# Rebalanced slot schedule for the projection and finish stages, with the exponential and the row statistics split over different Vector slots

A Trainium2 kernel in raw Bass, reviewed for correctness before it was run.

## The reference

~~~python
import numpy as np
import jax
import jax.numpy as jnp
def _softmax(x, axis=-1):
    return jax.nn.softmax(x, axis=axis)
def _gelu(x):
    return jax.nn.gelu(x, approximate=True)
def _silu(x):
    return jax.nn.silu(x)
def _sigmoid(x):
    return jax.nn.sigmoid(x)
def _layernorm(x, axis=-1, eps=1e-05):
    m = jnp.mean(x, axis=axis, keepdims=True)
    v = jnp.var(x, axis=axis, keepdims=True)
    return (x - m) / jnp.sqrt(v + eps)
def _scatter_add(tgt, idx, src, axis=0):
    return tgt.at[idx].add(src)
def _segment_sum(src, seg, n):
    return jax.ops.segment_sum(src, seg, n)
kernel_name = 'mk_seq_preln_d1_jaxref_r4_5a07e1'
def setup_inputs(seed: int=0):
    np.random.seed(seed)
    _w = jnp.asarray
    def _L0_attn_setup():
        import jax, jax.numpy as jnp
        import numpy as np
        EPS = 1e-05
        def exp_map_at_origin(v, c):
            sqrt_c = jnp.sqrt(c)
            v_norm = jnp.maximum(jnp.linalg.norm(v, axis=-1, keepdims=True), EPS)
            return 1.0 / sqrt_c * jnp.tanh(sqrt_c * v_norm) * (v / v_norm)
        def log_map_at_origin(y, c):
            sqrt_c = jnp.sqrt(c)
            y_norm = jnp.maximum(jnp.linalg.norm(y, axis=-1, keepdims=True), EPS)
            y_norm_clamped = jnp.minimum(y_norm, 1.0 / sqrt_c - EPS)
            return 1.0 / sqrt_c * jnp.arctanh(sqrt_c * y_norm_clamped) * (y / y_norm)
        def poincare_distance(x, y, c):
            sqrt_c = jnp.sqrt(c)
            xns = jnp.sum(x * x, axis=-1, keepdims=True)
            yns = jnp.sum(y * y, axis=-1, keepdims=True)
            xy = jnp.einsum('bhsd,bhtd->bhst', x, y)
            xnsb = xns
            ynsb = jnp.swapaxes(yns, -2, -1)
            diff_norm_sq = xnsb - 2.0 * xy + ynsb
            denom = jnp.maximum((1.0 - c * xnsb) * (1.0 - c * ynsb), EPS)
            arg = jnp.maximum(1.0 + 2.0 * c * diff_norm_sq / denom, 1.0 + EPS)
            return 1.0 / sqrt_c * jnp.arccosh(arg)
        key = jax.random.key(seed)
        ks = jax.random.split(key, 5)
        B, S, D = (2, 256, 256)
        x = jax.random.normal(ks[0], (B, S, D), dtype=jnp.float32)
        scale = 0.02
        W_q = scale * jax.random.normal(ks[1], (D, D), dtype=jnp.float32)
        W_k = scale * jax.random.normal(ks[2], (D, D), dtype=jnp.float32)
        W_v = scale * jax.random.normal(ks[3], (D, D), dtype=jnp.float32)
        W_o = scale * jax.random.normal(ks[4], (D, D), dtype=jnp.float32)
        return {'x': x, 'W_q': W_q, 'W_k': W_k, 'W_v': W_v, 'W_o': W_o, 'log_c': jnp.zeros((), jnp.float32), 'beta': jnp.zeros((), jnp.float32), 'attention_bias': jnp.zeros((), jnp.float32)}
    _L0_attn_in = _L0_attn_setup()
    def _L0_ffn_setup():
        import jax, jax.numpy as jnp
        import numpy as np
        FEATURES = 256
        D_IN = 256
        def fp8_gemm_optimized(x, input_scale, kernel, kernel_scale):
            s_in = input_scale[0]
            s_k = kernel_scale[0]
            x_q = (x.astype(jnp.float32) / s_in).astype(jnp.float8_e4m3fn)
            k_q = (kernel.astype(jnp.float32) / s_k).astype(jnp.float8_e4m3fn)
            y = jnp.dot(x_q.astype(jnp.float32), k_q.astype(jnp.float32), preferred_element_type=jnp.float32)
            return y * (s_in * s_k)
        key = jax.random.key(seed)
        kx, kk, kb = jax.random.split(key, 3)
        x = jax.random.normal(kx, (4, 2048, D_IN), dtype=jnp.float32)
        limit = np.sqrt(6.0 / (D_IN + FEATURES)).astype(np.float32)
        kernel = jax.random.uniform(kk, (D_IN, FEATURES), dtype=jnp.float32, minval=-limit, maxval=limit).astype(jnp.bfloat16)
        input_scale = jnp.ones((1,), dtype=jnp.float32)
        kernel_scale = jnp.ones((1,), dtype=jnp.float32)
        bias = jnp.zeros((FEATURES,), dtype=jnp.bfloat16)
        return {'x': x, 'kernel': kernel, 'input_scale': input_scale, 'kernel_scale': kernel_scale, 'bias': bias}
    _L0_ffn_in = _L0_ffn_setup()
    _d = {'L0_attn_x': _L0_attn_in['x'], 'L0_attn_W_q': _L0_attn_in['W_q'], 'L0_attn_W_k': _L0_attn_in['W_k'], 'L0_attn_W_v': _L0_attn_in['W_v'], 'L0_attn_W_o': _L0_attn_in['W_o'], 'L0_attn_log_c': _L0_attn_in['log_c'], 'L0_attn_beta': _L0_attn_in['beta'], 'L0_attn_attention_bias': _L0_attn_in['attention_bias'], 'L0_ffn_kernel': _L0_ffn_in['kernel'], 'L0_ffn_input_scale': _L0_ffn_in['input_scale'], 'L0_ffn_kernel_scale': _L0_ffn_in['kernel_scale'], 'L0_ffn_bias': _L0_ffn_in['bias']}
    _x0 = _d['L0_attn_x']
    _d['L0_attn_x'] = jax.random.normal(jax.random.fold_in(jax.random.key(seed), 1), (8, 1024, 256), dtype=_x0.dtype)
    del _x0
    return _d
def reference(L0_attn_x, L0_attn_W_q, L0_attn_W_k, L0_attn_W_v, L0_attn_W_o, L0_attn_log_c, L0_attn_beta, L0_attn_attention_bias, L0_ffn_kernel, L0_ffn_input_scale, L0_ffn_kernel_scale, L0_ffn_bias):
    def _L0_attn_ref(x, W_q, W_k, W_v, W_o, log_c, beta, attention_bias):
        import jax, jax.numpy as jnp
        import numpy as np
        EPS = 1e-05
        def exp_map_at_origin(v, c):
            sqrt_c = jnp.sqrt(c)
            v_norm = jnp.maximum(jnp.linalg.norm(v, axis=-1, keepdims=True), EPS)
            return 1.0 / sqrt_c * jnp.tanh(sqrt_c * v_norm) * (v / v_norm)
        def log_map_at_origin(y, c):
            sqrt_c = jnp.sqrt(c)
            y_norm = jnp.maximum(jnp.linalg.norm(y, axis=-1, keepdims=True), EPS)
            y_norm_clamped = jnp.minimum(y_norm, 1.0 / sqrt_c - EPS)
            return 1.0 / sqrt_c * jnp.arctanh(sqrt_c * y_norm_clamped) * (y / y_norm)
        def poincare_distance(x, y, c):
            sqrt_c = jnp.sqrt(c)
            xns = jnp.sum(x * x, axis=-1, keepdims=True)
            yns = jnp.sum(y * y, axis=-1, keepdims=True)
            xy = jnp.einsum('bhsd,bhtd->bhst', x, y)
            xnsb = xns
            ynsb = jnp.swapaxes(yns, -2, -1)
            diff_norm_sq = xnsb - 2.0 * xy + ynsb
            denom = jnp.maximum((1.0 - c * xnsb) * (1.0 - c * ynsb), EPS)
            arg = jnp.maximum(1.0 + 2.0 * c * diff_norm_sq / denom, 1.0 + EPS)
            return 1.0 / sqrt_c * jnp.arccosh(arg)
        B, S, D = x.shape
        H = 16
        dh = D // H
        c = jax.nn.softplus(log_c)
        beta_pos = jax.nn.softplus(beta)
        def split_heads(t):
            return jnp.transpose(t.reshape(B, S, H, dh), (0, 2, 1, 3))
        q_t = split_heads(x @ W_q.T)
        k_t = split_heads(x @ W_k.T)
        v_t = split_heads(x @ W_v.T)
        q_h = exp_map_at_origin(q_t, c)
        k_h = exp_map_at_origin(k_t, c)
        v_h = exp_map_at_origin(v_t, c)
        dist = poincare_distance(q_h, k_h, c)
        scores = -beta_pos * dist - attention_bias
        weights = jax.nn.softmax(scores, axis=-1)
        v_tan = log_map_at_origin(v_h, c)
        out_tan = jnp.einsum('bhst,bhtd->bhsd', weights, v_tan)
        out_hyp = exp_map_at_origin(out_tan, c)
        out_heads_tan = log_map_at_origin(out_hyp, c)
        concat = jnp.transpose(out_heads_tan, (0, 2, 1, 3)).reshape(B, S, D)
        return concat @ W_o.T
    def _L0_ffn_ref(x, kernel, input_scale, kernel_scale, bias):
        import jax, jax.numpy as jnp
        import numpy as np
        FEATURES = 256
        D_IN = 256
        def fp8_gemm_optimized(x, input_scale, kernel, kernel_scale):
            s_in = input_scale[0]
            s_k = kernel_scale[0]
            x_q = (x.astype(jnp.float32) / s_in).astype(jnp.float8_e4m3fn)
            k_q = (kernel.astype(jnp.float32) / s_k).astype(jnp.float8_e4m3fn)
            y = jnp.dot(x_q.astype(jnp.float32), k_q.astype(jnp.float32), preferred_element_type=jnp.float32)
            return y * (s_in * s_k)
        dtype = jnp.bfloat16
        x = x.astype(dtype)
        orig_shape = x.shape
        x2 = x.reshape(-1, x.shape[-1])
        y = fp8_gemm_optimized(x2, input_scale, kernel, kernel_scale)
        y = y.astype(dtype) + bias
        return y.reshape(orig_shape[:-1] + (FEATURES,))
    x = L0_attn_x
    x = x + _L0_attn_ref(_layernorm(x, axis=-1), L0_attn_W_q, L0_attn_W_k, L0_attn_W_v, L0_attn_W_o, L0_attn_log_c, L0_attn_beta, L0_attn_attention_bias)
    x = x + _L0_ffn_ref(_layernorm(x, axis=-1), L0_ffn_kernel, L0_ffn_input_scale, L0_ffn_kernel_scale, L0_ffn_bias)
    return x
_drawn_inputs = setup_inputs
def setup_inputs(seed=0):
    import zlib
    import numpy as np
    out = dict(_drawn_inputs(seed))
    spreads = {'L0_ffn_bias': (0.0, 0.1)}
    factors = {'L0_attn_W_q': 8.0, 'L0_attn_W_k': 8.0, 'L0_attn_W_v': 6.168, 'L0_attn_W_o': 6.331}
    for name, (base, spread) in spreads.items():
        noise = np.random.default_rng([zlib.crc32(name.encode()), seed]).standard_normal(out[name].shape)
        drawn = base * np.exp(spread * noise) if base else spread * noise
        out[name] = jnp.asarray(drawn.astype(out[name].dtype))
    for name, factor in factors.items():
        out[name] = (out[name] * factor).astype(out[name].dtype)
    return out
~~~

## The kernel before

This version passed the check below.

Parts that the change does not touch are left out, as marked.

~~~python
import math
from contextlib import ExitStack
import concourse.bass as bass
from concourse import mybir
ALU = mybir.AluOpType
ACT = mybir.ActivationFunctionType
AX = mybir.AxisListType
F32 = mybir.dt.float32
BF16 = mybir.dt.bfloat16
I32 = mybir.dt.int32
P = 128
ACT_SET = "natural_log_exp_and_others"
EPS = 1e-5
U_EXACT = 500.0
A_FLOOR = 1e-8
THETA_MAX = 14.4
EXPONENT_MAX = 60.0
B, S, D = 8, 1024, 256
H, DH = 16, 16
HG, HPG = 4, 4
GT = 4
GTOK = GT * P
NG = B * S // GTOK
KT = S // P
RD = 18
RU = 19
HB = 32
NS = 16
VW = DH + NS
PW = 2 * DH + NS
STEPS = HG * KT
N = NG * STEPS
UNIT = 4
RING = 4
FLT_MAX = 3.4028234e38
BOTH = 2
EARLY = 4
PROJECT_SLOTS = 37
FINISH_SLOTS = 35
PROJECT_USES = {("X", 0): (4, BOTH), ("X", 1): (5, BOTH),
                ("M", 0): (7, BOTH), ("M", 1): (8, BOTH), ("M", 2): (10, BOTH), ("M", 3): (11, BOTH),
                ("M", 4): (12, BOTH), ("M", 5): (15, BOTH), ("M", 6): (16, BOTH), ("M", 7): (17, BOTH),
                ("R", 0): (26, BOTH), ("R", 1): (27, BOTH), ("R", 2): (28, BOTH), ("A", 0): (28, 1),
                ("R", 3): (29, BOTH), ("R", 4): (30, 1), ("R", 5): (31, BOTH), ("A", 1): (31, 1),
                ("R", 6): (32, BOTH), ("R", 7): (33, BOTH)}
TOLD = 12
FINISH_USES = {("T", 0): (9, BOTH), ("T", 1): (14, BOTH), ("W", 0): (15, BOTH), ("W", 1): (16, BOTH),
               ("W", 2): (17, BOTH), ("W", 3): (19, BOTH),
               ("Q", 0): (30, BOTH), ("Y", 0): (31, 0), ("Y", 1): (31, 1)}
BARE = (5,)
SHORT_SLOTS = {10: (10, 11, 12, 13), 11: (14,), 12: (15,), 13: (16,), 14: (17, 18), 15: (19,), 16: (20, 21), 17: (22,),
               18: (23,), 19: (24,), 20: (25,), 21: (26, 27), 22: (28, 29, 30), 23: (31, 32), 24: (33,), 25: (34,),
               26: (), 27: (), 28: (), 29: (), 30: (), 31: ()}
SUM_STEPS = 10
FIRST_USES = {("A", 0): (2, 0), ("R", 4): (2, 0), ("A", 1): (2, 0), ("R", 5): (3, BOTH), ("R", 6): (6, BOTH),
              ("R", 7): (14, BOTH), ("R", 0): (17, BOTH), ("R", 1): (19, BOTH), ("R", 2): (20, BOTH),
              ("R", 3): (21, BOTH)}
SECOND_USES = dict(PROJECT_USES)
SECOND_USES.update({("M", 2): (9, BOTH), ("M", 4): (12, BOTH), ("M", 5): (13, BOTH), ("M", 6): (15, BOTH), ("M", 7): (16, BOTH),
                    ("R", 0): (26, 1), ("R", 1): (27, 0), ("A", 0): (27, 1), ("R", 2): (28, 0), ("R", 3): (28, 1),
                    ("R", 4): (29, BOTH), ("R", 5): (30, 0), ("A", 1): (30, 1), ("R", 6): (31, 0), ("R", 7): (31, 1)})
FIRST_FILLS = ([("X", 0, 0, 6), ("X", 0, 1, 7)] + [("M", 0, i, (2, 3, 4, 5, 6, 7, 2, 3)[i]) for i in range(8)]
               + [("X", 1, 0, 4), ("X", 1, 1, 5)] + [("M", 1, i, (6, 7, 2, 3, 4, 5, 6, 7)[i]) for i in range(8)]
               + [("R", 0, 4, 4), ("R", 0, 0, 5)]
               + [("R", 0, i, bank) for i, bank in ((5, 6), (1, 7), (6, 6), (2, 7), (7, 6), (3, 7))])
FIRST_PLACE = {(kind, n, i): j for j, (kind, n, i, bank) in enumerate(FIRST_FILLS)}
class Shared:
    pass
class Steps:
    def __init__(self, eng, sem, start):
        self.eng, self.sem, self.start, self.n = eng, sem, start, 0
    def __call__(self, ins):
        ins.then_inc(self.sem, 1)
        self.n += 1
        self.eng.wait_ge(self.sem, self.start + self.n)
    def mark(self, ins):
        ins.then_inc(self.sem, 1)
        self.n += 1
    def settle(self):
        self.eng.wait_ge(self.sem, self.start + self.n)
def quantise_e4m3fn(v, steps, values, spare, spare2, out):
    steps(v.tensor_scalar(spare.bitcast(I32), values.bitcast(I32), 0x7F800000, None, ALU.bitwise_and))
    steps(v.tensor_scalar(spare, spare, 2.0 ** -6, 1.5 * 2.0 ** 20, ALU.max, ALU.mult))
    steps(v.tensor_tensor(spare2, values, spare, ALU.add))
    steps(v.tensor_tensor(out, spare2, spare, ALU.subtract))
def hold(eng, passed):
    eng.sem_inc(passed, 1)
def _sb(nc, ctx, name, shape, dt=F32):
    return ctx.enter_context(nc.sbuf_tensor(name, shape, dt))
def _sem(nc, ctx, name):
    return ctx.enter_context(nc.semaphore(name))
def setup_stage(nc, ctx, g, scratch, kraw, kval, ktmp, ktmp2):
# ... lines 93 to 110 left out
    def pool_first(pool):
        step = Steps(pool, g_steps, 0)
        step.mark(pool.memset(g.ident[:, :], 0.0))
        step.mark(pool.memset(g.ident_b[:, :], 0.0))
        step.mark(pool.memset(g.sel[:, :], 0.0))
        pool.memset(ones_r, 1.0).then_inc(consts, 1)
        pool.memset(ones_rb, 1.0).then_inc(consts, 1)
# ... lines 118 to 154 left out
    def vector(v):
        step = Steps(v, v_steps, 0)
        v.wait_ge(sc_ps, 2)
        step(v.tensor_copy(t[:, 0:5], g.ps[:, 0, 0:5]))
        step.mark(v.tensor_copy(g.bias_b[:, :], g.ps[:, 1, 0:D]))
        step(v.tensor_scalar(t[:, 20:22], t[:, 0:2], -1.0, None, ALU.mult))
        v.tensor_tensor(t[:, 6:8], t[:, 0:2], t[:, 20:22], ALU.min).then_inc(to_act, 1)
        step(v.tensor_scalar(t[:, 22:24], t[:, 0:2], 0.0, None, ALU.max))
        v.wait_ge(to_dve, 2)
        v.tensor_tensor(g.sc[:, 0:2], t[:, 22:24], t[:, 10:12], ALU.add).then_inc(to_act, 1)
# ... lines 165 to 198 left out
    p = Shared()
    p.sync, p.sync_kernel, p.pool_first, p.tensor, p.scalar_weights = sync, sync_kernel, pool_first, tensor, scalar_weights
    p.scalar_constants, p.vector, p.vector_kernel = scalar_constants, vector, vector_kernel
    p.await_constants, p.await_eab, p.await_weights = await_constants, await_eab, await_weights
    return p
SEED = 1597463007.0
ROUND = 1.5 * 2.0 ** 23
POWER = tuple((-math.log(2.0)) ** k / math.factorial(k) for k in (7, 6, 5, 4, 3, 2, 1))
def root_guess(v, step, x, y):
    step(v.tensor_scalar(y.bitcast(I32), x.bitcast(I32), -0.5, SEED, ALU.mult, ALU.add))
def exponential_first(v, step, x, scale, t, r):
    step(v.tensor_scalar(t, x, scale, -126.0, ALU.mult, ALU.max))
    step(v.tensor_scalar(r, t, ROUND, None, ALU.add))
    step(v.scalar_tensor_tensor(t, r, ROUND, t, ALU.subtract, ALU.subtract))
def exponential_second(v, step, t, r, p):
    step.mark(v.tensor_scalar(r.bitcast(I32), r, ROUND - 127.0, 2.0 ** 23, ALU.subtract, ALU.mult))
    step(v.tensor_scalar(p, t, POWER[0], POWER[1], ALU.mult, ALU.add))
    step(v.tensor_tensor(p, p, t, ALU.mult))
    for c in POWER[2:]:
        step(v.scalar_tensor_tensor(p, p, c, t, ALU.add, ALU.mult))
    step(v.scalar_tensor_tensor(p, p, 1.0, r, ALU.add, ALU.mult))
def newton(v, step, x, y, t, times):
    for _ in range(times):
        step(v.tensor_tensor(t, y, y, ALU.mult))
        step(v.scalar_tensor_tensor(t, t, -0.5, x, ALU.mult, ALU.mult))
        step(v.scalar_tensor_tensor(y, t, 1.5, y, ALU.add, ALU.mult))
class Uses:
    def __init__(self):
        self.place = {}
    def add(self, key):
        self.place[key] = len(self.place)
    def before(self, key):
        return self.place[key]
    def after(self, key):
        return self.place[key] + 1
def at(table, slot, half):
    return [key for key, where in table.items() if where == (slot, half) or (half, where) == (1, (slot, BOTH))]
def begun(table, slot):
    return [key for key, where in table.items() if where == (slot, BOTH)]
def halves(part, items):
    items = list(items)
    return items if part is None else items[:len(items) // 2] if part == 0 else items[len(items) // 2:]
def project_stage(nc, ctx, g, a, uses):
# ... lines 242 to 248 left out
    sqr = sb("sqr", [P, 3 * D])
    ss, y, y2 = (sb(n, [P, GT, 3 * H]) for n in ("ss", "y", "y2"))
    nrm, e, rp, tn, tt, f, a4 = (sb(n, [P, GT, 2 * H]) for n in ("nrm", "e", "rp", "tn", "tt", "f", "a4"))
    vg = sb("vg", [P, GT, H])
    rows = sb("rows", [P, 2, GT, H, HB])
    amax = sb("amax", [P, 2 * H])
    amax_r = sb("amax_r", [2 * H, 1])
    amx = sb("amx", [1, 2, 2 * H])
    prod = sb("prod", [1, 3, H])
    (x_in, xn_rdy, n_rdy, e_rdy, v_rdy, rows_rdy, amax_rdy, amax_r_rdy, d_steps, o_steps) = (
        _sem(nc, ctx, "pr_" + n) for n in (
            "x_in", "xn", "n", "e", "v_rdy", "rows", "amax", "amax_r", "v_steps", "open_steps"))
    (x1_in, p_filled, p_copied, a_filled, squared, reduced, p_steps, zeroed, g_steps) = (
        _sem(nc, ctx, "pr_" + n) for n in (
            "x1_in", "p_filled", "p_copied", "a_filled", "squared", "reduced", "p_steps", "zeroed", "g_steps"))
    qkv1 = a.k_T[:, 1].rearrange("p g s -> p (g s)")[:, 0:GT * 3 * D].rearrange("p (t h d) -> p t h d", t=GT, d=DH)
    def x_of(n):
        return a.x1 if n == 1 else xt
    def qkv_of(n):
        return qkv1 if n == 1 else qkv
    def squares(t):
        return a.q_T[:, 1 + t // 2].rearrange("p g s -> p (g s)")[:, (t % 2) * GTOK * 2:(t % 2) * GTOK * 2 + 3 * D]
    OWN = {0: 9, 1: 10, 9: 2, 12: 2, 16: 2, 18: 3, 19: 4, 20: 3, 21: 7, 22: 9, 23: 6, 24: 5, 25: 4}
    PER = sum(OWN.values())
    def pool_zero(pool, setup):
        step = Steps(pool, zeroed, 0)
        pool.wait_ge(xn_rdy, 1)
        step(pool.memset(rows[:, :, :, :, DH:], 0.0))
        step(pool.memset(a.vals[:, :, :, :, DH:VW], 0.0))
        step(pool.memset(rows[:, 0, :, :, 16:17], 1.0))
        step(pool.memset(rows[:, 1, :, :, 17:18], -1.0))
        setup.await_eab(pool)
        for kt in range(KT):
            for half in range(2):
                ones = a.vals[half * 64:half * 64 + 64, :, kt, :, DH + 2 * kt + half]
                step(pool.tensor_scalar(ones, ones, g.EAB[half * 64:half * 64 + 64], None, ALU.add))
        assert step.n == ZEROED
    ZEROED = 4 + NS
    def sync(sp, n, k):
        if k == 6 and n + 1 < NG:
            sp.wait_ge(a.b7_filled, uses.after(("X", n, 1)))
            sp.dma_start(xt[:, :, :], g.x_g[n + 1]).then_inc(x_in, 16)
# ... lines 291 to 313 left out
    def fill(pe, n, key, bank, part=None):
# ... lines 315 to 329 left out
        elif i == 0:
            pe.wait_ge(amax_rdy, n + 1)
            ins = pe.transpose(bank[0:2 * H, 0:P], amax[:, :], g.ident[:, :])
        else:
            pe.wait_ge(amax_r_rdy, n + 1)
            ins = pe.transpose(bank[0:1, 0:2 * H], amax_r[:, :], g.ident[0:2 * H, 0:2 * H])
        return ins
    def tensor(pe, n, key, part=None):
        kind, i = key
        if part != 1:
            if uses.before((kind, n, i)):
                pe.wait_ge(a.b7_copied, uses.before((kind, n, i)))
            else:
                pe.wait_ge(p_copied, len(FIRST_FILLS))
            if kind == "X" and i == 0:
                pe.wait_ge(xn_rdy, n + 1)
            if kind == "R" and i % HG == 0:
                pe.wait_ge(rows_rdy, 2 * n + (1 + i // HG if n >= 2 else 2 - i // HG))
        ins = fill(pe, n, key, g.ps[:, 7, :], part)
        if part != 0:
            ins.then_inc(a.b7_filled, 1)
    def first_tensor(pe, j):
# ... lines 352 to 355 left out
        if emptied:
            pe.wait_ge(p_copied, max(emptied))
        if kind == "X":
            pe.wait_ge(xn_rdy, n + 1)
# ... lines 360 to 388 left out
    def copy(v, n, key):
# ... lines 390 to 403 left out
        elif kind == "R":
            qk, hg = i // HG, i % HG
            if i == 0 and n >= 3:
                v.wait_ge(a.pv_done, STEPS * (n - 2))
                v.wait_ge(a.stored, 64 * n)
# ... lines 409 to 412 left out
        elif i == 0:
            v.tensor_reduce(amax_r[:, :], bank[0:2 * H, 0:P], AX.X, ALU.max).then_inc(amax_r_rdy, 1)
            if n:
                v.wait_ge(amax_r_rdy, n + 1)
                v.sem_inc(a.b7_copied, 1)
        else:
# ... lines 419 to 423 left out
            for j, (uq, uk) in enumerate(pairs):
                step.mark(v.tensor_tensor(prod[:, j, :], amx[:, uq, 0:H], amx[:, uk, H:], ALU.mult))
            step.settle()
            for j, (uq, uk) in enumerate(pairs):
                step.mark(v.tensor_reduce(prod[:, j, 0:HG], prod[:, j, :].rearrange("p (g h) -> p g h", g=HG), AX.X,
                                          ALU.max))
            step.settle()
            for j, (uq, uk) in enumerate(pairs):
                o = ((2 * b + uq) * 2 + uk) * HG
                step.mark(v.tensor_scalar(a.opens[:, o:o + HG], prod[:, j, 0:HG], EPS, None, ALU.is_gt))
            step.settle()
            assert step.n == (4 if u == 0 else 10)
            v.sem_inc(a.open_rdy, 1)
    def scalar(act, n, k):
        if k == 22:
            act.wait_ge(n_rdy, n + 1)
            act.activation(e[:, :, :], nrm[:, :, :], ACT.Exp, scale=g.M2SC).then_inc(e_rdy, 1)
    def first_vector(v, n, step):
        for t in range(GT):
            v.wait_ge(squared, GT * n + t + 1)
            v.tensor_reduce(ss[:, t, :], squares(t).rearrange("p (h d) -> p h d", d=DH), AX.X, ALU.add).then_inc(
                reduced, 1)
        v.wait_ge(reduced, GT * n + GT)
        step(v.tensor_scalar(ss[:, :, :], ss[:, :, :], EPS * EPS, None, ALU.max))
        for k in (19, 20, 21, 35):
            if k == 35 and n == 0:
                v.wait_ge(zeroed, ZEROED)
            vector(v, n, k, step)
        vector(v, n, 23, step)
        vector(v, n, 24, step)
        if n == 1:
            v.wait_ge(p_filled, len(FIRST_FILLS))
        vector(v, n, 25, step)
        scale_rows(v, n, (1, 0) if n == 0 else (1,))
    def scale_rows(v, n, which):
        for qk in which:
            v.tensor_tensor(rows[:, qk, :, :, 0:DH], qkv_of(n)[:, :, qk * H:(qk + 1) * H, :],
                            f[:, :, qk * H:(qk + 1) * H].unsqueeze(3).broadcast_to([P, GT, H, DH]),
                            ALU.mult).then_inc(rows_rdy, 1)
    def vector(v, n, k, first=None):
        b, u = n // 2, n % 2
        step = first or Steps(v, d_steps, PER * (n - 2) + sum(count for slot, count in OWN.items() if slot < k))
        xt, qkv = x_of(n), qkv_of(n)
        yqk, ssqk = y[:, :, 0:2 * H], ss[:, :, 0:2 * H]
        if k == 0:
            if n == 1:
                v.wait_ge(x1_in, 16)
            else:
                v.wait_ge(x_in, 16 * max(n, 1))
            for t in range(GT):
                step.mark(v.bn_stats(stats[:, t, :], xt[:, t, :]))
            step.settle()
            for t in range(GT):
                step.mark(v.bn_aggr(mv[:, t, :], stats[:, t, :]))
            step.settle()
            step(v.tensor_scalar(veps[:, :], mv[:, :, 1], EPS, None, ALU.add))
        if k == 1:
            root_guess(v, step, veps[:, :], rstd[:, :])
            newton(v, step, veps[:, :], rstd[:, :], rtmp[:, :], 3)
        if k == 2:
            for t in range(GT):
                ins = v.tensor_scalar(xt[:, t, :], xt[:, t, :], mv[:, t, 0:1], rstd[:, t:t + 1],
                                      ALU.subtract, ALU.mult)
            ins.then_inc(xn_rdy, 1)
        if k in (9, 12, 16, 18):
            t = {9: 0, 12: 1, 16: 2, 18: 3}[k]
            v.wait_ge(a.b7_copied, uses.after(("M", n, 2 * t + 1)))
            src = qkv[:, t].rearrange("p h d -> p (h d)")
            step(v.tensor_tensor(sqr[:, :], src, src, ALU.mult))
            step(v.tensor_reduce(ss[:, t, :], sqr[:, :].rearrange("p (h d) -> p h d", d=DH), AX.X, ALU.add))
            if t == GT - 1:
                step(v.tensor_scalar(ss[:, :, :], ss[:, :, :], EPS * EPS, None, ALU.max))
        if k == 19:
            root_guess(v, step, ss[:, :, :], y[:, :, :])
            newton(v, step, ss[:, :, :], y[:, :, :], y2[:, :, :], 1)
        if k == 20:
            newton(v, step, ss[:, :, :], y[:, :, :], y2[:, :, :], 1)
        if k == 21:
            newton(v, step, ss[:, :, :], y[:, :, :], y2[:, :, :], 1)
            if first:
                v.tensor_tensor(nrm[:, :, :], ssqk, yqk, ALU.mult).then_inc(n_rdy, 1)
            else:
                step(v.tensor_tensor(nrm[:, :, :], ssqk, yqk, ALU.mult))
                exponential_first(v, step, nrm[:, :, :], g.M2SL, rp[:, :, :], tt[:, :, :])
        if k == 22 and not first:
            exponential_second(v, step, rp[:, :, :], tt[:, :, :], e[:, :, :])
        if k == (31 if n == 2 else 35):
            step = first or Steps(v, g_steps, 2 * (n - 2))
            step(v.tensor_scalar(vg[:, :, :], y[:, :, 2 * H:], g.ZS, 1.0, ALU.mult, ALU.min))
            step(v.tensor_scalar(vg[:, :, :], vg[:, :, :], g.EAB, None, ALU.mult))
            if b >= 2:
                v.wait_ge(a.pv_done, 2 * STEPS * (b - 1))
                v.wait_ge(a.stored, 64 * n)
            for odd in range(2):
                v.tensor_tensor(a.vals[:, b % 2, u * GT:(u + 1) * GT, :, VW * odd:VW * odd + DH],
                                qkv[:, :, 2 * H + odd::2, :],
                                vg[:, :, odd::2].unsqueeze(3).broadcast_to([P, GT, H // 2, DH]),
                                ALU.mult).then_inc(v_rdy, 1)
        if k == 23:
            if first:
                v.wait_ge(e_rdy, n + 1)
            step(v.tensor_scalar(rp[:, :, :], e[:, :, :], 1.0, None, ALU.add))
            step(v.reciprocal(rp[:, :, :], rp[:, :, :]))
            step.mark(v.tensor_scalar(tn[:, :, :], e[:, :, :], -1.0, 1.0, ALU.mult, ALU.add))
            step(v.tensor_tensor(a4[:, :, :], e[:, :, :], rp[:, :, :], ALU.mult))
            step.mark(v.tensor_tensor(tn[:, :, :], tn[:, :, :], rp[:, :, :], ALU.mult))
            step(v.tensor_tensor(a4[:, :, :], a4[:, :, :], rp[:, :, :], ALU.mult))
        if k == 24:
            step.mark(v.tensor_tensor(tt[:, :, :], tn[:, :, :], tn[:, :, :], ALU.mult))
            step.mark(v.tensor_tensor(f[:, :, 0:H], tn[:, :, 0:H], yqk[:, :, 0:H], ALU.mult))
            step.mark(v.scalar_tensor_tensor(f[:, :, H:], tn[:, :, H:], 2.0, yqk[:, :, H:], ALU.mult, ALU.mult))
            step(v.tensor_scalar(a4[:, :, :], a4[:, :, :], 4.0, A_FLOOR, ALU.mult, ALU.max))
            step(v.reciprocal(rp[:, :, :], a4[:, :, :]))
        if k == 25:
            if n >= 4:
                v.wait_ge(a.stored, 64 * n)
            step.mark(v.tensor_copy(rows[:, 0, :, :, 17], tt[:, :, 0:H]))
            step.mark(v.tensor_copy(rows[:, 0, :, :, 18], rp[:, :, 0:H]))
            step.mark(v.tensor_copy(a.rk[:, b % 2, :, u * GT:(u + 1) * GT], rp[:, :, H:].rearrange("p t h -> p h t")))
            step.mark(v.tensor_scalar(rows[:, 1, :, :, 16], tt[:, :, H:], -1.0, None, ALU.mult))
            v.tensor_reduce(amax[:, :], a4[:, :, :].rearrange("p t h -> p h t"), AX.X, ALU.max).then_inc(amax_rdy, 1)
            if n >= 2:
                scale_rows(v, n, (0,))
        if k == 26:
            scale_rows(v, n, (1,))
        assert first or k in (31, 35) or step.n == OWN.get(k, 0), (k, step.n)
    p = Shared()
    p.pool_zero, p.sync, p.tensor, p.copy, p.scalar, p.vector = pool_zero, sync, tensor, copy, scalar, vector
    p.first_sync, p.first_tensor, p.first_largest, p.await_largest = first_sync, first_tensor, first_largest, await_largest
    p.first_scalar, p.first_vector, p.p_steps, p.scale_rows = first_scalar, first_vector, p_steps, scale_rows
    p.v_rdy, p.p_copied = v_rdy, p_copied
    return p
def finish_stage(nc, ctx, g, prefix, on, b7_filled, b7_copied, uses):
    def sb(name, shape, dt=F32):
        return _sb(nc, ctx, prefix + name, shape, dt)
    xt = sb("xt", [P, GT, D])
    sq = sb("osq", [P, GT, H, DH])
    ss, y, y2 = (sb("o" + n, [P, GT, H]) for n in ("ss", "y", "y2"))
    ocT = sb("ocT", [P, 2, GTOK])
    x1 = sb("x1", [P, GT, D])
    stats, mv = sb("stats", [P, GT, 6]), sb("mv", [P, GT, 2])
    veps, rstd, rtmp, rmax = (sb(n, [P, GT]) for n in ("veps", "rstd", "rtmp", "rmax"))
# ... lines 566 to 573 left out
    OWN = {3: 1, 4: 2, 6: 11, 15: 1, 16: 1, 17: 1, 19: 1, 20: 5, 22: 10, 23: 4, 24: 2, 25: 2, 27: 2, 33: 1}
    PER = sum(OWN.values())
    def sync(sp, n, k):
        if k == 2:
            if n >= 1:
                sp.wait_ge(steps_v, PER * (n - 1) + sum(count for slot, count in OWN.items() if slot <= 27))
            sp.dma_start(xt[:, :, :], g.x_g[n]).then_inc(f_in, 16)
        if k == 34:
            sp.wait_ge(res_rdy, n + 1)
            sp.dma_start(g.out_g[n], x1[:, :, :]).then_inc(res_out, 16)
    def tensor(pe, n, key, part=None):
        kind, i = key
        bank = g.ps[:, 7, :]
        if part != 1:
            if uses.before((kind, n, i)):
                pe.wait_ge(b7_copied, uses.before((kind, n, i)))
            if kind == "T" and i == 0:
                pe.wait_ge(oc_rdy, n + 1)
            if kind == "Q":
# ... lines 593 to 632 left out
    def vector(v, n, k, on_rdy=None):
        step = Steps(v, steps_v, PER * n + sum(count for slot, count in OWN.items() if slot < k))
        if k == 3:
            if on_rdy is not None:
                v.wait_ge(*on_rdy)
            step(v.tensor_tensor(sq[:, :, :, :], on[:, :, :, :], on[:, :, :, :], ALU.mult))
        if k == 4:
            step(v.tensor_reduce(ss[:, :, :], sq[:, :, :, :], AX.X, ALU.add))
            step(v.tensor_scalar(ss[:, :, :], ss[:, :, :], EPS * EPS, None, ALU.max))
        if k == 6:
            root_guess(v, step, ss[:, :, :], y[:, :, :])
            newton(v, step, ss[:, :, :], y[:, :, :], y2[:, :, :], 3)
            step(v.tensor_scalar(y[:, :, :], y[:, :, :], g.ZS, 1.0, ALU.mult, ALU.min))
        if k == 7:
# ... lines 647 to 650 left out
        if k in (15, 16, 17, 19):
            t = {15: 0, 16: 1, 17: 2, 19: 3}[k]
            v.wait_ge(b7_copied, uses.after(("W", n, t)))
            step.mark(v.bn_stats(stats[:, t, :], x1[:, t, :]))
        if k == 20:
            step.settle()
            for t in range(GT):
                step.mark(v.bn_aggr(mv[:, t, :], stats[:, t, :]))
            step.settle()
            step(v.tensor_scalar(veps[:, :], mv[:, :, 1], EPS, None, ALU.add))
        if k == 22:
            root_guess(v, step, veps[:, :], rstd[:, :])
            newton(v, step, veps[:, :], rstd[:, :], rtmp[:, :], 3)
        if k == 23:
            for t in range(GT):
                step.mark(v.tensor_scalar(xb[:, t, :], x1[:, t, :], mv[:, t, 0:1], rstd[:, t:t + 1],
                                          ALU.subtract, ALU.mult))
            step.settle()
# ... lines 669 to 671 left out
        if k == 25:
            step(v.tensor_scalar(sp1, sp1, 2.0 ** -6, 1.5 * 2.0 ** 20, ALU.max, ALU.mult))
            step(v.tensor_tensor(sp2, vf, sp1, ALU.add))
        if k == 26:
            v.tensor_tensor(xq[:, :, :].rearrange("p t d -> p (t d)"), sp2, sp1, ALU.subtract).then_inc(xq_rdy, 1)
        if k == 27:
            step(v.tensor_reduce(rmax[:, :], xt[:, :, :], AX.X, ALU.max, apply_absolute_value=True))
            step(v.tensor_scalar(rmax[:, :], rmax[:, :], FLT_MAX / 464.001, 0.0, ALU.mult, ALU.mult))
        if k == 33:
# ... lines 681 to 686 left out
            ins.then_inc(res_rdy, 1)
        assert step.n == OWN.get(k, 0), (k, step.n)
    (l_steps, l_scaled, l_filled, l_act, l_vec) = (
        _sem(nc, ctx, prefix + "last_" + n) for n in ("steps", "scaled", "filled", "act", "vec"))
    LAST_OWN = {27: 1, 28: 2, 29: 7, 30: 4}
    LAST = NG - 1
# ... lines 693 to 698 left out
    def last_heads(v, step, hs, pieces):
# ... lines 700 to 702 left out
        if 28 in pieces:
            step(v.tensor_reduce(ss[:, :, hs], sq[:, :, hs, :], AX.X, ALU.add))
            step(v.tensor_scalar(ss[:, :, hs], ss[:, :, hs], EPS * EPS, None, ALU.max))
        if 29 in pieces:
            root_guess(v, step, ss[:, :, hs], y[:, :, hs])
            newton(v, step, ss[:, :, hs], y[:, :, hs], y2[:, :, hs], 2)
        if 30 in pieces:
            newton(v, step, ss[:, :, hs], y[:, :, hs], y2[:, :, hs], 1)
            step(v.tensor_scalar(y[:, :, hs], y[:, :, hs], g.ZS, 1.0, ALU.mult, ALU.min))
        if 31 in pieces:
# ... lines 713 to 768 left out
    def last_vector(v, largest_weight, general_flag):
# ... lines 770 to 776 left out
        for t in range(GT):
            v.wait_ge(l_filled, 3 + t)
            step(v.tensor_tensor(x1[:, t, :], xt[:, t, :], g.ps[:, 2 + t, 0:D], ALU.add))
            step.mark(v.bn_stats(stats[:, t, :], x1[:, t, :]))
        step.settle()
        for t in range(GT):
            step.mark(v.bn_aggr(mv[:, t, :], stats[:, t, :]))
        step.settle()
        step(v.tensor_scalar(veps[:, :], mv[:, :, 1], EPS, None, ALU.add))
        root_guess(v, step, veps[:, :], rstd[:, :])
        newton(v, step, veps[:, :], rstd[:, :], rtmp[:, :], 3)
        for t in range(GT):
            step.mark(v.tensor_scalar(xb[:, t, :], x1[:, t, :], mv[:, t, 0:1], rstd[:, t:t + 1],
                                      ALU.subtract, ALU.mult))
        step.settle()
        step(v.tensor_scalar(vf, xb[:, :, :].rearrange("p t d -> p (t d)"), g.INV_SIN, None, ALU.mult))
        step(v.tensor_scalar(sp1.bitcast(I32), vf.bitcast(I32), 0x7F800000, None, ALU.bitwise_and))
        step(v.tensor_scalar(sp1, sp1, 2.0 ** -6, 1.5 * 2.0 ** 20, ALU.max, ALU.mult))
        step(v.tensor_tensor(sp2, vf, sp1, ALU.add))
        v.tensor_tensor(xq[:, :, :].rearrange("p t d -> p (t d)"), sp2, sp1, ALU.subtract).then_inc(xq_rdy, 1)
        step(v.tensor_reduce(rmax[:, :], xt[:, :, :], AX.X, ALU.max, apply_absolute_value=True))
        step(v.tensor_scalar(rmax[:, :], rmax[:, :], FLT_MAX / 464.001, 0.0, ALU.mult, ALU.mult))
        general_flag()
# ... lines 800 to 816 left out
def emit_layer(nc, g):
    with ExitStack() as ctx:
# ... lines 819 to 827 left out
        U = sb("U", [P, RING, HPG, GTOK])
# ... lines 829 to 841 left out
        LAST = NG - 1
        def in_step(G, s, half):
            found = []
            if s % KT == SUM_STEPS % KT and half == 0:
                x = HG * G + (s - SUM_STEPS) // KT
                if 0 <= x < NG * HG and G < NG:
                    found.append(("S", x // HG, x % HG))
            found += [(kind, n, i) for n, k in finished(G, s) for kind, i in at(FINISH_USES, k, half)]
            found += [(kind, n, i) for n, k in projected(G, s) for kind, i in at(project_uses(n), k, half)]
            if G == 0:
                found += [(kind, 1, i) for kind, i in at(FIRST_USES, s, half)]
            return found
        def projected(G, s):
            slots = [(2, k) for k in ([], [], [0, 1], [2, 3])[s]] if G == 0 and s < 4 else [(2, STEPS * G + s)]
            slots += [(n, STEPS * (G + 2 - n) + s + EARLY) for n in range(3, NG)]
            return [(n, k) for n, k in slots if 0 <= k < PROJECT_SLOTS]
        def project_uses(n):
            return SECOND_USES if n == 2 else PROJECT_USES
        def finished(G, s):
            slots = [(n, STEPS * (G - 1 - n) + s) for n in range(LAST - 1)]
            slots += [(LAST - 1, k) for k in SHORT_SLOTS.get(s, (s,)) if G == LAST]
            return [(n, k) for n, k in slots if 0 <= k < FINISH_SLOTS]
        uses = Uses()
# ... lines 865 to 877 left out
        QUERY_STEP, KERNEL_STEP = 3, 12
# ... lines 879 to 889 left out
        def flags_of(n):
            G, hg, kt = split(n)
            return max(G, 2 * (G // 2) + kt // UNIT) + 1
        def await_flag(eng, name):
            eng.wait_ge(max_steps, 5)
            g.needed[name] = eng.value_load(g.flag[0:1, 0:1], min_val=0, max_val=2 * P)
        g.needed = {}
        with nc.Block() as block:
            @block.sync
            def _(sp):
# ... lines 900 to 916 left out
                for n in range(N):
                    G, s = n // STEPS, n % STEPS
                    if n % KT == UNIT and n + KT < N:
                        load_rq(n // KT + 1)
                    if n == 21:
# ... lines 922 to 935 left out
            def _(pe):
# ... lines 937 to 941 left out
                def distances(n, second):
# ... lines 943 to 945 left out
                    b, pair = G // 2, banks(n)[second]
                    if not second:
                        turned(G, hg)
                        turned(2 * b + kt // 4, HG + hg)
                    if second and n >= 1:
                        pe.wait_ge(freed, n)
                    if not second and n >= 2:
                        pe.wait_ge(freed, n - 1)
                    for i in range(2):
# ... lines 955 to 959 left out
                def values(n):
# ... lines 961 to 964 left out
                    if n == 0:
                        pe.wait_ge(project.p_copied, FIRST_PLACE["R", 0, 7] + 1)
                    if kt == 0 and n >= KT:
                        pe.wait_ge(ot_done, n // KT)
                    for h in range(HPG):
# ... lines 970 to 979 left out
                def use(kind, n, i, part=None):
                    if kind == "S":
                        turn_sums(n, i)
                    elif (kind, i) in FINISH_USES:
                        finish.tensor(pe, n, (kind, i), part)
                    else:
# ... lines 986 to 1005 left out
                for n in range(N):
# ... lines 1007 to 1011 left out
                    both = [(kind, m, i) for m, k in projected(G, s) for kind, i in begun(project_uses(m), k)]
                    both += [(kind, m, i) for m, k in finished(G, s) for kind, i in begun(FINISH_USES, k)]
                    if G == 0:
                        both += [(kind, 1, i) for kind, i in begun(FIRST_USES, s)]
# ... lines 1016 to 1019 left out
                    for key in both:
                        use(*key, 0)
                    unused = n > 2 and s not in BARE and not in_step(G, s, 0) + in_step(G, s, 1)
                    if unused:
                        keep_busy(first_use[n])
# ... lines 1025 to 1042 left out
            def _(act):
                act.preload_act_table_set(ACT_SET)
                exponent = act.alloc_register("exponent")
                def first_copies(kinds, n, numbers):
                    for j, (kind, m, i, bank) in enumerate(FIRST_FILLS):
                        if kind in kinds and m == n and i in numbers:
                            project.first_scalar(act, j)
                def other_copies():
# ... lines 1051 to 1065 left out
                def unit(n0, is_open):
                    if is_open and n0:
                        power(n0 - 1, freed, ln_open)
                    if is_open and n0 == 0:
                        other_copies()
                        project.scalar(act, 1, 22)
# ... lines 1072 to 1110 left out
            def _(v):
# ... lines 1112 to 1200 left out
                def largest_weight():
                    v.wait_ge(past_rdy, 1)
                    v.tensor_scalar(red[:, 1:2], g.NEGB, -EXPONENT_MAX / THETA_MAX, None, ALU.is_lt).then_inc(max_steps, 1)
                    v.tensor_reduce(red[:, 0:1], cm[:, :], AX.X, ALU.max).then_inc(max_steps, 1)
                    v.wait_ge(max_steps, 2)
                    v.tensor_scalar(red[:, 0:1], red[:, 0:1], past[:, :], None, ALU.is_gt).then_inc(max_steps, 1)
# ... lines 1207 to 1244 left out
def emit_general(nc, g):
    with ExitStack() as ctx:
# ... lines 1247 to 1252 left out
        X, Z, T = sb("X", [P, S]), sb("Z", [P, S]), sb("T", [P, S])
        WT = sb("WT", [P, KT, P])
# ... lines 1255 to 1258 left out
        GIN = 16 * 4
# ... lines 1260 to 1277 left out
        with nc.Block() as block:
# ... lines 1279 to 1335 left out
            def _(v):
# ... lines 1337 to 1342 left out
                def body(b, hg, c, odd, t, n):
# ... lines 1344 to 1354 left out
                    step(v.tensor_scalar(X[:, :], T[:, :], -2.0, 1.0, ALU.mult, ALU.add))
                    v.tensor_scalar(X[:, :], X[:, :], 1.0 + EPS, None, ALU.max).then_inc(v_rdy, 1)
                    v.wait_ge(v_rdy, 8 * n + 3)
                    step(v.tensor_scalar(T[:, :], X[:, :], -1.0, None, ALU.add))
# ... lines 1359 to 1372 left out
def layer_kernel(nc, x, W_q, W_k, W_v, W_o, log_c, beta, attention_bias, ffn_w, input_scale, kernel_scale,
# ... lines 1374 to 1380 left out
    g.q_d = nc.dram_tensor("q_scratch", [B, P, HG, S], F32, kind="Internal").ap()
    g.k_d = nc.dram_tensor("k_scratch", [B, P, HG, S], F32, kind="Internal").ap()
    g.v_d = nc.dram_tensor("v_scratch", [B, P, KT, H // 2 * PW], F32, kind="Internal").ap()
    g.rk_d = nc.dram_tensor("rk_scratch", [B, P, H, KT], F32, kind="Internal").ap()
    g.o_d = nc.dram_tensor("o_scratch", [B, KT, P, D], F32, kind="Internal").ap()
    with ExitStack() as root:
        def sb(name, shape, dt=F32):
            return root.enter_context(nc.sbuf_tensor(name, shape, dt))
# ... lines 1389 to 1396 left out
        g.ps = root.enter_context(nc.psum_tensor("ps", [P, 8, 512], F32))
# ... lines 1398 to 1402 left out
_INS = ["L0_attn_x", "L0_attn_W_q", "L0_attn_W_k", "L0_attn_W_v", "L0_attn_W_o", "L0_attn_log_c", "L0_attn_beta",
        "L0_attn_attention_bias", "L0_ffn_kernel", "L0_ffn_input_scale", "L0_ffn_kernel_scale", "L0_ffn_bias"]
def kernel(**inputs):
# ... lines 1406 to 1410 left out
    for name in _INS:
# ... lines 1412 to 1415 left out
        args.append(nc.dram_tensor(f"in_{name}_dram", a.shape, mybir.dt.from_np(a.dtype), kind="ExternalInput").ap())
    shape = inputs["L0_attn_x"].shape
    args.append(nc.dram_tensor("out_0_dram", shape, F32, kind="ExternalOutput").ap())
# ... lines 1419 to 1422 left out
~~~

## The change

The change moves bank-7 uses and Vector work between the 32 steps of each group, so that the projections of the next tiles and the finish of the previous ones fill the steps more evenly. The `M` matmuls move earlier, `T 0` moves next to `T 1`, and the Newton iterations, exponential, reciprocal and row statistics are regrouped under slots 18 to 25. The polynomial is cut in two with `exponential_last`, and the maximum over `a4` is taken earlier, so that the `A 0` transpose can come before the `R` ones. The prologue's `first_vector` and the `OWN` counts are adapted to the new slot numbers.

~~~diff
--- before.py
+++ after.py
@@ -37,29 +37,30 @@
 EARLY = 4
 PROJECT_SLOTS = 37
 FINISH_SLOTS = 35
 PROJECT_USES = {("X", 0): (4, BOTH), ("X", 1): (5, BOTH),
-                ("M", 0): (7, BOTH), ("M", 1): (8, BOTH), ("M", 2): (10, BOTH), ("M", 3): (11, BOTH),
-                ("M", 4): (12, BOTH), ("M", 5): (15, BOTH), ("M", 6): (16, BOTH), ("M", 7): (17, BOTH),
-                ("R", 0): (26, BOTH), ("R", 1): (27, BOTH), ("R", 2): (28, BOTH), ("A", 0): (28, 1),
-                ("R", 3): (29, BOTH), ("R", 4): (30, 1), ("R", 5): (31, BOTH), ("A", 1): (31, 1),
+                ("M", 0): (7, BOTH), ("M", 1): (8, BOTH), ("M", 2): (9, BOTH), ("M", 3): (11, BOTH),
+                ("M", 4): (12, BOTH), ("M", 5): (13, BOTH), ("M", 6): (15, BOTH), ("M", 7): (16, BOTH),
+                ("A", 0): (24, 1), ("R", 0): (25, BOTH), ("R", 1): (26, BOTH), ("R", 2): (27, BOTH),
+                ("R", 3): (28, BOTH), ("R", 4): (29, BOTH), ("R", 5): (31, 0), ("A", 1): (31, 1),
                 ("R", 6): (32, BOTH), ("R", 7): (33, BOTH)}
 TOLD = 12
-FINISH_USES = {("T", 0): (9, BOTH), ("T", 1): (14, BOTH), ("W", 0): (15, BOTH), ("W", 1): (16, BOTH),
+FINISH_USES = {("T", 0): (13, BOTH), ("T", 1): (14, BOTH), ("W", 0): (15, BOTH), ("W", 1): (16, BOTH),
                ("W", 2): (17, BOTH), ("W", 3): (19, BOTH),
                ("Q", 0): (30, BOTH), ("Y", 0): (31, 0), ("Y", 1): (31, 1)}
-BARE = (5,)
-SHORT_SLOTS = {10: (10, 11, 12, 13), 11: (14,), 12: (15,), 13: (16,), 14: (17, 18), 15: (19,), 16: (20, 21), 17: (22,),
+BARE = (6,)
+SHORT_SLOTS = {8: (8, 9, 10, 11, 12), 9: (13,), 10: (), 11: (14,), 12: (15,), 13: (16,), 14: (17, 18), 15: (19,), 16: (20, 21),
+               17: (22,),
                18: (23,), 19: (24,), 20: (25,), 21: (26, 27), 22: (28, 29, 30), 23: (31, 32), 24: (33,), 25: (34,),
                26: (), 27: (), 28: (), 29: (), 30: (), 31: ()}
 SUM_STEPS = 10
 FIRST_USES = {("A", 0): (2, 0), ("R", 4): (2, 0), ("A", 1): (2, 0), ("R", 5): (3, BOTH), ("R", 6): (6, BOTH),
               ("R", 7): (14, BOTH), ("R", 0): (17, BOTH), ("R", 1): (19, BOTH), ("R", 2): (20, BOTH),
               ("R", 3): (21, BOTH)}
 SECOND_USES = dict(PROJECT_USES)
-SECOND_USES.update({("M", 2): (9, BOTH), ("M", 4): (12, BOTH), ("M", 5): (13, BOTH), ("M", 6): (15, BOTH), ("M", 7): (16, BOTH),
-                    ("R", 0): (26, 1), ("R", 1): (27, 0), ("A", 0): (27, 1), ("R", 2): (28, 0), ("R", 3): (28, 1),
-                    ("R", 4): (29, BOTH), ("R", 5): (30, 0), ("A", 1): (30, 1), ("R", 6): (31, 0), ("R", 7): (31, 1)})
+SECOND_USES.update({("M", 2): (9, BOTH), ("M", 3): (11, BOTH),
+                    ("R", 0): (25, BOTH), ("R", 1): (27, 0), ("R", 2): (27, 1), ("R", 3): (28, 0), ("R", 4): (28, 1),
+                    ("R", 5): (29, BOTH), ("R", 6): (30, 0), ("A", 1): (30, 1), ("R", 7): (31, BOTH)})
 FIRST_FILLS = ([("X", 0, 0, 6), ("X", 0, 1, 7)] + [("M", 0, i, (2, 3, 4, 5, 6, 7, 2, 3)[i]) for i in range(8)]
                + [("X", 1, 0, 4), ("X", 1, 1, 5)] + [("M", 1, i, (6, 7, 2, 3, 4, 5, 6, 7)[i]) for i in range(8)]
                + [("R", 0, 4, 4), ("R", 0, 0, 5)]
                + [("R", 0, i, bank) for i, bank in ((5, 6), (1, 7), (6, 6), (2, 7), (7, 6), (3, 7))])
@@ -213,9 +214,11 @@
 def exponential_second(v, step, t, r, p):
     step.mark(v.tensor_scalar(r.bitcast(I32), r, ROUND - 127.0, 2.0 ** 23, ALU.subtract, ALU.mult))
     step(v.tensor_scalar(p, t, POWER[0], POWER[1], ALU.mult, ALU.add))
     step(v.tensor_tensor(p, p, t, ALU.mult))
-    for c in POWER[2:]:
+    step(v.scalar_tensor_tensor(p, p, POWER[2], t, ALU.add, ALU.mult))
+def exponential_last(v, step, t, r, p):
+    for c in POWER[3:]:
         step(v.scalar_tensor_tensor(p, p, c, t, ALU.add, ALU.mult))
     step(v.scalar_tensor_tensor(p, p, 1.0, r, ALU.add, ALU.mult))
 def newton(v, step, x, y, t, times):
     for _ in range(times):
@@ -267,9 +270,9 @@
     def qkv_of(n):
         return qkv1 if n == 1 else qkv
     def squares(t):
         return a.q_T[:, 1 + t // 2].rearrange("p g s -> p (g s)")[:, (t % 2) * GTOK * 2:(t % 2) * GTOK * 2 + 3 * D]
-    OWN = {0: 9, 1: 10, 9: 2, 12: 2, 16: 2, 18: 3, 19: 4, 20: 3, 21: 7, 22: 9, 23: 6, 24: 5, 25: 4}
+    OWN = {0: 9, 1: 10, 9: 2, 12: 2, 15: 2, 17: 3, 18: 7, 19: 7, 20: 4, 21: 7, 22: 4, 23: 5, 24: 4}
     PER = sum(OWN.values())
     def pool_zero(pool, setup):
         step = Steps(pool, zeroed, 0)
         pool.wait_ge(xn_rdy, 1)
@@ -444,9 +447,9 @@
             v.tensor_reduce(ss[:, t, :], squares(t).rearrange("p (h d) -> p h d", d=DH), AX.X, ALU.add).then_inc(
                 reduced, 1)
         v.wait_ge(reduced, GT * n + GT)
         step(v.tensor_scalar(ss[:, :, :], ss[:, :, :], EPS * EPS, None, ALU.max))
-        for k in (19, 20, 21, 35):
+        for k in (18, 19, 35):
             if k == 35 and n == 0:
                 v.wait_ge(zeroed, ZEROED)
             vector(v, n, k, step)
         vector(v, n, 23, step)
@@ -484,29 +487,27 @@
             for t in range(GT):
                 ins = v.tensor_scalar(xt[:, t, :], xt[:, t, :], mv[:, t, 0:1], rstd[:, t:t + 1],
                                       ALU.subtract, ALU.mult)
             ins.then_inc(xn_rdy, 1)
-        if k in (9, 12, 16, 18):
-            t = {9: 0, 12: 1, 16: 2, 18: 3}[k]
+        if k in (9, 12, 15, 17):
+            t = {9: 0, 12: 1, 15: 2, 17: 3}[k]
             v.wait_ge(a.b7_copied, uses.after(("M", n, 2 * t + 1)))
             src = qkv[:, t].rearrange("p h d -> p (h d)")
             step(v.tensor_tensor(sqr[:, :], src, src, ALU.mult))
             step(v.tensor_reduce(ss[:, t, :], sqr[:, :].rearrange("p (h d) -> p h d", d=DH), AX.X, ALU.add))
             if t == GT - 1:
                 step(v.tensor_scalar(ss[:, :, :], ss[:, :, :], EPS * EPS, None, ALU.max))
+        if k == 18:
+            root_guess(v, step, ss[:, :, :], y[:, :, :])
+            newton(v, step, ss[:, :, :], y[:, :, :], y2[:, :, :], 2)
         if k == 19:
-            root_guess(v, step, ss[:, :, :], y[:, :, :])
-            newton(v, step, ss[:, :, :], y[:, :, :], y2[:, :, :], 1)
-        if k == 20:
-            newton(v, step, ss[:, :, :], y[:, :, :], y2[:, :, :], 1)
-        if k == 21:
             newton(v, step, ss[:, :, :], y[:, :, :], y2[:, :, :], 1)
             if first:
                 v.tensor_tensor(nrm[:, :, :], ssqk, yqk, ALU.mult).then_inc(n_rdy, 1)
             else:
                 step(v.tensor_tensor(nrm[:, :, :], ssqk, yqk, ALU.mult))
                 exponential_first(v, step, nrm[:, :, :], g.M2SL, rp[:, :, :], tt[:, :, :])
-        if k == 22 and not first:
+        if k == 20:
             exponential_second(v, step, rp[:, :, :], tt[:, :, :], e[:, :, :])
         if k == (31 if n == 2 else 35):
             step = first or Steps(v, g_steps, 2 * (n - 2))
             step(v.tensor_scalar(vg[:, :, :], y[:, :, 2 * H:], g.ZS, 1.0, ALU.mult, ALU.min))
@@ -518,34 +519,37 @@
                 v.tensor_tensor(a.vals[:, b % 2, u * GT:(u + 1) * GT, :, VW * odd:VW * odd + DH],
                                 qkv[:, :, 2 * H + odd::2, :],
                                 vg[:, :, odd::2].unsqueeze(3).broadcast_to([P, GT, H // 2, DH]),
                                 ALU.mult).then_inc(v_rdy, 1)
-        if k == 23:
+        if k == 21:
             if first:
                 v.wait_ge(e_rdy, n + 1)
+            else:
+                exponential_last(v, step, rp[:, :, :], tt[:, :, :], e[:, :, :])
             step(v.tensor_scalar(rp[:, :, :], e[:, :, :], 1.0, None, ALU.add))
             step(v.reciprocal(rp[:, :, :], rp[:, :, :]))
+        if k == 22:
             step.mark(v.tensor_scalar(tn[:, :, :], e[:, :, :], -1.0, 1.0, ALU.mult, ALU.add))
             step(v.tensor_tensor(a4[:, :, :], e[:, :, :], rp[:, :, :], ALU.mult))
             step.mark(v.tensor_tensor(tn[:, :, :], tn[:, :, :], rp[:, :, :], ALU.mult))
             step(v.tensor_tensor(a4[:, :, :], a4[:, :, :], rp[:, :, :], ALU.mult))
-        if k == 24:
+        if k == 23:
+            step.mark(v.tensor_scalar(a4[:, :, :], a4[:, :, :], 4.0, A_FLOOR, ALU.mult, ALU.max))
             step.mark(v.tensor_tensor(tt[:, :, :], tn[:, :, :], tn[:, :, :], ALU.mult))
             step.mark(v.tensor_tensor(f[:, :, 0:H], tn[:, :, 0:H], yqk[:, :, 0:H], ALU.mult))
-            step.mark(v.scalar_tensor_tensor(f[:, :, H:], tn[:, :, H:], 2.0, yqk[:, :, H:], ALU.mult, ALU.mult))
-            step(v.tensor_scalar(a4[:, :, :], a4[:, :, :], 4.0, A_FLOOR, ALU.mult, ALU.max))
+            step(v.scalar_tensor_tensor(f[:, :, H:], tn[:, :, H:], 2.0, yqk[:, :, H:], ALU.mult, ALU.mult))
+            v.tensor_reduce(amax[:, :], a4[:, :, :].rearrange("p t h -> p h t"), AX.X, ALU.max).then_inc(amax_rdy, 1)
             step(v.reciprocal(rp[:, :, :], a4[:, :, :]))
-        if k == 25:
+        if k == 24:
             if n >= 4:
                 v.wait_ge(a.stored, 64 * n)
             step.mark(v.tensor_copy(rows[:, 0, :, :, 17], tt[:, :, 0:H]))
             step.mark(v.tensor_copy(rows[:, 0, :, :, 18], rp[:, :, 0:H]))
             step.mark(v.tensor_copy(a.rk[:, b % 2, :, u * GT:(u + 1) * GT], rp[:, :, H:].rearrange("p t h -> p h t")))
             step.mark(v.tensor_scalar(rows[:, 1, :, :, 16], tt[:, :, H:], -1.0, None, ALU.mult))
-            v.tensor_reduce(amax[:, :], a4[:, :, :].rearrange("p t h -> p h t"), AX.X, ALU.max).then_inc(amax_rdy, 1)
             if n >= 2:
                 scale_rows(v, n, (0,))
-        if k == 26:
+        if k == 25:
             scale_rows(v, n, (1,))
         assert first or k in (31, 35) or step.n == OWN.get(k, 0), (k, step.n)
     p = Shared()
     p.pool_zero, p.sync, p.tensor, p.copy, p.scalar, p.vector = pool_zero, sync, tensor, copy, scalar, vector
~~~

## The check

The check is the build for the chip, then a run in the instruction-level simulator with its race detector on. The run must end, and the outputs must be finite and agree with the reference within bounds. The ways it can end:

A. it passes
B. a data race: two accesses to the same memory (SBUF, PSUM or DRAM) that nothing orders, a PSUM bank conflict among them
C. a semaphore race: a wait that different increments can meet, or an increment or clear that is not ordered with a wait and can change what the wait sees
D. deadlock or hang: instructions wait on each other for ever, whether the build finds the cycle, the simulator stops, or the run times out
E. NaN or inf turns up in an output or on the way
F. wrong values: finite, but they differ from the reference by more than the check allows
G. a read of memory that was never written or still holds another tile's data, or an access out of bounds
H. the build refuses the kernel: no space, an operand or instruction that the hardware rules do not allow, or a check of the builder such as low-precision accumulation
I. the chip stops the program with an error

## The review, before the run

**Prologue, tiles 0 and 1 (least trust).** `first_vector` does not go through the slot tables. It calls `vector` with literal slot numbers. The loop becomes `for k in (18, 19, 35)`, but the lines after it are unchanged: `vector(v, n, 23, step)`, `vector(v, n, 24, step)`, the `p_filled` wait for n == 1, `vector(v, n, 25, step)`, then `scale_rows(...)`.

The bodies behind those numbers have moved down:
- Old 23 (the `e_rdy` wait, `rp`, `tn`, `a4`) is now split over 21 and 22.
- Old 24 is now 23, old 25 is now 24 and old 26 is now 25.

`first_vector` therefore never runs 21 or 22, and `projected` only yields n >= 2, so nothing else runs them for tiles 0 and 1.

For n = 0, after slot 35, the first Vector instruction of slot 23 is `tensor_scalar(a4, a4, 4.0, A_FLOOR, ALU.mult, ALU.max)`. Nothing has written `a4`. The next is `tt = tn * tn`, with `tn` unwritten, and then `f` from `tn`. These are plain `sb(...)` tensors. `pool_zero` clears only `rows` and the padding of `a.vals`, and the visible aliases (`qkv1`, `squares`) use `k_T` and `q_T`. Unwritten SBUF is NaN in the simulator. Even if `max` swallowed the NaN in `a4`, `tt` and `f` would be NaN, and they flow into `rows`, the distances and the softmax.

**Later damage from the same mismatch.**
- With `first`, slot 25 now runs `scale_rows(v, n, (1,))`, and the explicit `scale_rows` repeats it. Tile 0 raises `rows_rdy` by 3 instead of 2. PE's wait of 1 for tile 0's first K-row transpose can pass while the second scaling rewrites `rows[:, 1]`.
- The n == 1 wait on `p_filled` now follows the writes to `rows[:, 0, :, :, 17]` and 18, which are in slot 24. PE may still be transposing tile 0's rows.
- The `e_rdy` wait is skipped, so that wait no longer orders ACT's read of `nrm` for tile 0 before the write for tile 1.

The first two are race candidates, but they come after the first read of `a4` and `tn`.

**Counts for n >= 2.**
- Slot 18 has 1 + 6 = 7 steps.
- Slot 19 has 3 + 1 + 3 = 7.
- Slot 20 has 4.
- Slot 21 has 5 + 2 = 7.
- Slots 22, 23 and 24 have 4, 5 and 4.
- These match `OWN`, and `PER` stays 66. The assert excuses calls with `first`, so the build does not see the prologue error.

**Exponential split.** `exponential_second` now ends with `POWER[2]`. `exponential_last` takes the other four coefficients and the final scale. The product is unchanged, and `rp` and `tt` are not touched between slots 20 and 21.

**Slot 23 order for n >= 2.** The `step` on the second half of `f` settles the marked `a4` write before `tensor_reduce(amax)` and the reciprocal read it. Safe.

**Bank 7, steady state.** With `EARLY = 4`, projection uses fall on steps 0, 1, 3, 4, 5, 7, 8, 9, 11, 12, 20–25 and 27–29. Finish uses fall on 13–17, 19, 30 and 31, and sums on half 0 of 2, 10, 18 and 26. They do not collide. `BARE = (6,)` is an unused step.

**Tile 2 and the last group.** For tile 2, `A 0` at (24, 1) follows slot 23's `amax_rdy`, and R 0 to R 7 run from 25 to 31 without meeting `FIRST_USES` (last at 21). `SHORT_SLOTS` covers 8 to 13 at steps 8 and 9 and leaves step 10 for the sum. No cycle found.

**PSUM, shapes, dtypes.** Nothing visible changes in bank shapes or operand types.

The only doubt is how the fault is reported: as a NaN, as an unwritten read, or as one of the races if NaN is not checked on the way.

Chances: A 3%, B 13%, C 2%, D 2%, E 50%, F 3%, G 25%, H 2%, I 0%.

Forecast: E

## The result

The version read memory that it had not written, or went out of bounds.

~~~text
RuntimeError: Attempt to read data for sbuf tensor a4 (id: 47) accessed memory that's uninitialized
~~~

## The repair

A later version passed the same check. Against the failing version:

~~~diff
--- before.py
+++ after.py
@@ -446,23 +446,23 @@
             v.wait_ge(squared, GT * n + t + 1)
             v.tensor_reduce(ss[:, t, :], squares(t).rearrange("p (h d) -> p h d", d=DH), AX.X, ALU.add).then_inc(
                 reduced, 1)
         v.wait_ge(reduced, GT * n + GT)
         step(v.tensor_scalar(ss[:, :, :], ss[:, :, :], EPS * EPS, None, ALU.max))
         for k in (18, 19, 35):
             if k == 35 and n == 0:
                 v.wait_ge(zeroed, ZEROED)
             vector(v, n, k, step)
-        vector(v, n, 23, step)
-        vector(v, n, 24, step)
+        for k in (21, 22, 23):
+            vector(v, n, k, step)
         if n == 1:
             v.wait_ge(p_filled, len(FIRST_FILLS))
-        vector(v, n, 25, step)
+        vector(v, n, 24, step)
         scale_rows(v, n, (1, 0) if n == 0 else (1,))
     def scale_rows(v, n, which):
         for qk in which:
             v.tensor_tensor(rows[:, qk, :, :, 0:DH], qkv_of(n)[:, :, qk * H:(qk + 1) * H, :],
                             f[:, :, qk * H:(qk + 1) * H].unsqueeze(3).broadcast_to([P, GT, H, DH]),
                             ALU.mult).then_inc(rows_rdy, 1)
     def vector(v, n, k, first=None):
         b, u = n // 2, n % 2
         step = first or Steps(v, d_steps, PER * (n - 2) + sum(count for slot, count in OWN.items() if slot < k))
~~~

## Why

**The fault.** The change moves the bodies of `vector` to new slot numbers, but `first_vector` keeps three of the old ones. After the loop it still runs `vector(v, n, 23, step)`, `vector(v, n, 24, step)` and `vector(v, n, 25, step)`.

- Old slot 23 waited for `e_rdy` and computed `rp`, `tn` and `a4`. It is now split over 21 and 22.
- Old slot 24 is now 23, old slot 25 is now 24, and old slot 26 is now 25.

`first_vector` therefore runs 18, 19, 35, 23, 24, 25 and never 21 or 22. The slot tables do not make up for it: in `projected`, one list names tile 2 and the other is `range(3, NG)`, so the tables yield no slot of tiles 0 and 1.

**How the message comes about.** In the first call of `first_vector`, slot 18 works on `ss`, `y` and `y2`. Slot 19 goes on with these and writes `nrm`, and slot 35 writes `vg` and `a.vals`. None of them writes `a4`.

The next body is slot 23, whose first instruction is `v.tensor_scalar(a4[:, :, :], a4[:, :, :], 4.0, A_FLOOR, ALU.mult, ALU.max)`. It scales `a4` in place. The only visible code that gives `a4` a value without reading it is slot 22's `v.tensor_tensor(a4[:, :, :], e[:, :, :], rp[:, :, :], ALU.mult)`, which has not run. The simulator stops there: "Attempt to read data for sbuf tensor a4 (id: 47) accessed memory that's uninitialized".

The next instruction would have read `tn`, also unwritten. The run never got that far.

**What removes it.** The repair is confined to `first_vector`.

- `for k in (21, 22, 23):` restores the full chain. Slot 21 waits for `e_rdy` and makes `rp`, slot 22 writes `tn` and `a4`, and slot 23 scales `a4`. This cures the fault, because the missing computation now runs. Slot 20 stays out rightly: in the prologue `e` comes from ScalarE's `ACT.Exp` activation.
- `vector(v, n, 24, step)` in place of 25 puts the writes into `rows` and `a.rk` back behind the `p_filled` wait for tile 1. It also drops an extra `scale_rows(v, n, (1,))`, which new slot 25 would have issued before the explicit call. For tile 0 that makes 2 increments of `rows_rdy` instead of 3.

The second line is not needed to silence the message above, but with the first alone slot 24 would not run at all. By the code, the failing version had an extra increment and writes to `rows` before the wait. No run shows whether the checker would have reported them (not run).

**What has nothing to do with it.** The later version keeps `PROJECT_USES`, `FINISH_USES`, `SECOND_USES`, `SHORT_SLOTS`, `BARE`, `OWN`, the split into `exponential_second` and `exponential_last`, and the new place of the `amax` reduction. It passes with all of them.

The assert on `step.n` could not catch the slip, because it begins with `first or`.

**Not settled.** The calls of `first_vector` stand in lines left out, so the trip that stopped is inferred to be the first call, not shown.

## On a chip

By the code it would do harm on a chip too: `a4` and `tn` would hold whatever SBUF contained, so `f`, `rows` and `a.rk` for tiles 0 and 1, and with them the attention weights of batch element 0, would be computed from leftovers. This rests on the code alone and was not run.

## The review in hindsight

The review found the cause and the very instruction. It listed the order of slots in `first_vector`, saw that 21 and 22 are never run for tiles 0 and 1, and said of the in-place scaling: "Nothing has written `a4`." The deciding step was to compare the literal slot numbers in the unchanged lines with the moved bodies. It also saw that the assert excuses calls with `first`.

It chose another letter, E at 50% against G at 25%. The step that went wrong is not "Unwritten SBUF is NaN in the simulator" itself but what followed, tracing the NaN into `tt`, `f` and `rows`. That assumes that the read of `a4` completes and only its value is judged. The read of memory with no earlier write comes before any value made from it, so a check on the read itself would fire first. The code alone does not tell whether such a check exists; the tool message does. The review did name this doubt just before its chances.

The two race candidates it listed after that are consistent with the second line of the repair, but the run did not reach them.

## What to carry to other kernels

When stages are renumbered or split, look for every caller that names a stage by a literal number, above all prologues and epilogues that bypass the tables. For each such caller, write out the new bodies in order and check that each in-place update has an earlier write on that path. An assert that exempts the special path, such as one beginning with `first or`, gives no cover there. An unwritten operand can stop the simulator at the read itself, before any NaN reaches a result.
